# A change to a kernel

A Trainium2 kernel in Tile for eight cores. Each change is traced through the code before it is run; then its result is given, and at the end why.

## The reference

~~~python
import numpy as np
import jax
import jax.numpy as jnp
def _softmax(x, axis=-1):
    return jax.nn.softmax(x, axis=axis)
def _gelu(x):
    return jax.nn.gelu(x, approximate=True)
def _silu(x):
    return jax.nn.silu(x)
def _sigmoid(x):
    return jax.nn.sigmoid(x)
def _layernorm(x, axis=-1, eps=1e-05):
    m = jnp.mean(x, axis=axis, keepdims=True)
    v = jnp.var(x, axis=axis, keepdims=True)
    return (x - m) / jnp.sqrt(v + eps)
def _scatter_add(tgt, idx, src, axis=0):
    return tgt.at[idx].add(src)
def _segment_sum(src, seg, n):
    return jax.ops.segment_sum(src, seg, n)
kernel_name = 'mk_adj_resnorm_d2_adj_r2_0a8c50'
def setup_float32(seed: int=0):
    np.random.seed(seed)
    _w = jnp.asarray
    def _rec_inputs():
        import jax
        import jax.numpy as jnp
        _gk = jax.random.key(0)
        x = -0.0003482 + 1 * jax.random.normal(jax.random.fold_in(_gk, 1), (8, 1024, 512), jnp.float32)
        _a = jax.random.bernoulli(jax.random.fold_in(_gk, 2), 0.00390625, (8, 1024, 1024))
        _a = jnp.logical_or(_a, jnp.swapaxes(_a, -1, -2))
        _a = jnp.logical_or(_a, jnp.eye(1024, dtype=bool))
        _af = _a.astype(jnp.float32)
        _af = _af * jax.random.uniform(jax.random.fold_in(_gk, 3), (8, 1024, 1024), jnp.float32, 0.05, 0.999837)
        adj = _af
        return (x, adj)
    x, adj = _rec_inputs()
    def _L0_gnn_setup():
        import jax, jax.numpy as jnp
        import numpy as np
        B, K, D = (256, 36, 512)
        N_KERNELS = 4
        OUT_DIM = 512
        OUT_PER_KERNEL = OUT_DIM // N_KERNELS
        key = jax.random.key(0)
        k1, k2, k3, k4, k5 = jax.random.split(key, 5)
        neighbourhood_features = jax.random.normal(k1, (B, K, D), dtype=jnp.float32)
        region_relation_weights = jax.random.uniform(k2, (B, K, K), dtype=jnp.float32)
        mean_relation = jax.random.uniform(k3, (N_KERNELS,), dtype=jnp.float32)
        precision_relation = jax.random.uniform(k4, (N_KERNELS,), dtype=jnp.float32)
        bound = 1.0 / np.sqrt(D)
        W = jax.random.uniform(k5, (N_KERNELS, OUT_PER_KERNEL, D), dtype=jnp.float32, minval=-bound, maxval=bound)
        return {'neighbourhood_features': neighbourhood_features, 'region_relation_weights': region_relation_weights, 'mean_relation': mean_relation, 'precision_relation': precision_relation, 'W': W}
    _L0_gnn_all = _L0_gnn_setup()
    _L0_gnn_in = {k: v for k, v in _L0_gnn_all.items() if k in ('mean_relation', 'precision_relation', 'W')}
    del _L0_gnn_all
    def _L1_gnn_setup():
        import jax, jax.numpy as jnp
        import numpy as np
        B, N, H, E = (64, 256, 512, 4)
        BN_EPS = 1e-05
        key = jax.random.key(0)
        ks = jax.random.split(key, 6)
        x = jax.random.normal(ks[0], (B, N, H), dtype=jnp.float32)
        adj = jax.random.uniform(ks[1], (B, N, N), dtype=jnp.float32)
        stdv = 1.0 / np.sqrt(H)
        expert_w = jax.random.uniform(ks[2], (E, H, H), minval=-stdv, maxval=stdv, dtype=jnp.float32)
        r_std = 1.0 / np.sqrt(H)
        router_w = jax.random.uniform(ks[3], (H, E), minval=-r_std, maxval=r_std, dtype=jnp.float32)
        router_b = jax.random.uniform(ks[4], (E,), minval=-r_std, maxval=r_std, dtype=jnp.float32)
        bn_gamma = jnp.ones((E, H), dtype=jnp.float32)
        bn_beta = jnp.zeros((E, H), dtype=jnp.float32)
        return {'x': x, 'adj': adj, 'router_w': router_w, 'router_b': router_b, 'expert_w': expert_w, 'bn_gamma': bn_gamma, 'bn_beta': bn_beta}
    _L1_gnn_all = _L1_gnn_setup()
    _L1_gnn_in = {k: v for k, v in _L1_gnn_all.items() if k in ('router_w', 'router_b', 'expert_w', 'bn_gamma', 'bn_beta')}
    del _L1_gnn_all
    return {'x': x, 'adj': adj, 'L0_gnn_mean_relation': _L0_gnn_in['mean_relation'], 'L0_gnn_precision_relation': _L0_gnn_in['precision_relation'], 'L0_gnn_W': _L0_gnn_in['W'], 'L1_gnn_router_w': _L1_gnn_in['router_w'], 'L1_gnn_router_b': _L1_gnn_in['router_b'], 'L1_gnn_expert_w': _L1_gnn_in['expert_w'], 'L1_gnn_bn_gamma': _L1_gnn_in['bn_gamma'], 'L1_gnn_bn_beta': _L1_gnn_in['bn_beta']}
def reference_float32(x, adj, L0_gnn_mean_relation, L0_gnn_precision_relation, L0_gnn_W, L1_gnn_router_w, L1_gnn_router_b, L1_gnn_expert_w, L1_gnn_bn_gamma, L1_gnn_bn_beta):
    import jax
    import jax.numpy as jnp
    def _L0_gnn_ref(neighbourhood_features, region_relation_weights, mean_relation, precision_relation, W):
        import jax, jax.numpy as jnp
        import numpy as np
        B, K, D = (256, 36, 512)
        N_KERNELS = 4
        OUT_DIM = 512
        OUT_PER_KERNEL = OUT_DIM // N_KERNELS
        b, k, d = neighbourhood_features.shape
        diff = (region_relation_weights[..., None] - mean_relation) ** 2
        w = jnp.exp(-0.5 * diff / (1e-14 + precision_relation ** 2))
        w = w / jnp.sum(w, axis=-1, keepdims=True)
        ws = jnp.sum(w, axis=2)
        weighted = ws[..., None] * neighbourhood_features[:, :, None, :]
        out = jnp.einsum('bknd,nod->bkno', weighted, W)
        return out.reshape(b, k, -1)
    def _L1_gnn_ref(x, adj, router_w, router_b, expert_w, bn_gamma, bn_beta):
        import jax, jax.numpy as jnp
        import numpy as np
        B, N, H, E = (64, 256, 512, 4)
        BN_EPS = 1e-05
        scores = x.mean(axis=1) @ router_w + router_b
        top1 = jnp.argmax(scores, axis=-1)
        n_exp = expert_w.shape[0]
        W = expert_w[top1]
        support = jnp.einsum('bnh,bhk->bnk', x, W)
        out = jnp.einsum('bnm,bmk->bnk', adj, support)
        s = jax.ops.segment_sum(out.sum(axis=1), top1, num_segments=n_exp)
        ss = jax.ops.segment_sum((out * out).sum(axis=1), top1, num_segments=n_exp)
        cnt = jax.ops.segment_sum(jnp.ones_like(top1, dtype=out.dtype), top1, num_segments=n_exp) * out.shape[1]
        cnt = jnp.maximum(cnt, 1.0)[:, None]
        mean = s / cnt
        var = ss / cnt - mean * mean
        m = mean[top1][:, None, :]
        inv = jax.lax.rsqrt(var[top1][:, None, :] + BN_EPS)
        y = (out - m) * inv * bn_gamma[top1][:, None, :] + bn_beta[top1][:, None, :]
        return jax.nn.relu(y)
    x = _layernorm(x + _L0_gnn_ref(x, adj, L0_gnn_mean_relation, L0_gnn_precision_relation, L0_gnn_W), axis=-1)
    x = _layernorm(x + _L1_gnn_ref(x, adj, L1_gnn_router_w, L1_gnn_router_b, L1_gnn_expert_w, L1_gnn_bn_gamma, L1_gnn_bn_beta), axis=-1)
    return x
_drawn_inputs = setup_float32
def setup_float32(seed=0):
    import zlib
    import numpy as np
    out = dict(_drawn_inputs(seed))
    spreads = {'L1_gnn_bn_gamma': (1.0, 0.2), 'L1_gnn_bn_beta': (0.0, 0.1)}
    factors = {}
    for name, (base, spread) in spreads.items():
        noise = np.random.default_rng([zlib.crc32(name.encode()), seed]).standard_normal(out[name].shape)
        drawn = base * np.exp(spread * noise) if base else spread * noise
        out[name] = jnp.asarray(drawn.astype(out[name].dtype))
    for name, factor in factors.items():
        out[name] = (out[name] * factor).astype(out[name].dtype)
    return out
def setup_inputs():
    return {k: jnp.asarray(v).astype(jnp.bfloat16) for k, v in setup_float32(0).items()}
def reference(**inputs):
    out = reference_float32(**{k: v.astype(jnp.float32) for k, v in inputs.items()})
    return jax.tree.map(lambda v: v.astype(jnp.bfloat16), out)
~~~

## The kernel

This version passes the check below.

~~~python
from contextlib import ExitStack
import concourse.bass as bass
import concourse.tile as tile
from concourse import mybir
from concourse.masks import make_identity
from concourse.libnrt import PhysicalAddress
from concourse.replica_groups import (
    get_dma_mask_from_physical,
    logical_to_physical_core_id,
)
BF = mybir.dt.bfloat16
F32 = mybir.dt.float32
I32 = mybir.dt.int32
U16 = mybir.dt.uint16
A = mybir.ActivationFunctionType
OP = mybir.AluOpType
AX = mybir.AxisListType
ET = mybir.EngineType
CORES = ("core_a", "core_b", "hbm")
def input_shard_spec():
    return {"x": (CORES, None, None), "adj": (CORES, None, None)}
def rsqrt_newton(nc, pool, v, y, n, iters, tag):
    t = pool.tile([128, n], F32, name="nr_t" + tag)
    nc.vector.tensor_scalar(y.bitcast(I32), v.bitcast(I32), -0.5, float(0x5F3759DF), op0=OP.mult, op1=OP.add)
    for _ in range(iters):
        nc.vector.tensor_mul(t[:], y, y)
        nc.vector.scalar_tensor_tensor(t[:], t[:], -0.5, v, op0=OP.mult, op1=OP.mult)
        nc.vector.scalar_tensor_tensor(y, t[:], 1.5, y, op0=OP.add, op1=OP.mult)
def kernel(tc, ins, outs):
    nc = tc.nc
    x, adj, out = ins["x"], ins["adj"], outs[0]
    with (
        nc.allow_low_precision("bf16 pipeline"),
        tc.sbuf_pool(name="const", bufs=1) as cp,
        tc.sbuf_pool(name="big", bufs=1) as bp,
        tc.sbuf_pool(name="tiny", bufs=2) as tp,
        tc.psum_pool(name="pd", bufs=2) as pd,
        tc.psum_pool(name="pu", bufs=1) as pup,
        tc.psum_pool(name="ps", bufs=1) as psm,
        tc.psum_pool(name="pm", bufs=4) as pm,
        ExitStack() as ctx,
        ExitStack() as order,
    ):
        adjT = bp.tile([128, 8, 1024], BF, name="adjT")
        wT = cp.tile([128, 4, 512], BF, name="wT")
        xT = bp.tile([128, 4, 1024], BF, name="xT")
        xs = bp.tile([128, 8, 512], BF, name="xs")
        ew = bp.tile([128, 4, 4, 512], BF, name="ew")
        mp = cp.tile([128, 8], BF, name="mp")
        nc.scalar.dma_start(out=mp[:, 0:4], in_=ins["L0_gnn_mean_relation"][:].partition_broadcast(128))
        nc.scalar.dma_start(out=mp[:, 4:8], in_=ins["L0_gnn_precision_relation"][:].partition_broadcast(128))
        def load_adjT(c):
            nc.sync.dma_start_transpose(
                out=adjT[:, :, c * 128 : (c + 1) * 128], in_=adj[0, c * 128 : (c + 1) * 128, :]
            )
        load_adjT(0)
        load_adjT(1)
        nc.sync.dma_start_transpose(out=wT[:], in_=ins["L0_gnn_W"][:, :, :].rearrange("n o d -> (n o) d"))
        nc.sync.dma_start_transpose(out=xT[:, :, 0:512], in_=x[0, 0:512, :])
        nc.sync.dma_start(out=xs[:], in_=x[0, :, :].rearrange("(c p) d -> p c d", p=128))
        load_adjT(2)
        nc.sync.dma_start_transpose(out=xT[:, :, 512:1024], in_=x[0, 512:1024, :])
        for c in range(3, 8):
            load_adjT(c)
        rw = cp.tile([128, 4, 4], BF, name="rw")
        nc.sync.dma_start(out=rw[:], in_=ins["L1_gnn_router_w"][:, :].rearrange("(b p) e -> p b e", p=128))
        rb = cp.tile([128, 4], BF, name="rb")
        nc.sync.dma_start(out=rb[:], in_=ins["L1_gnn_router_b"][:].partition_broadcast(128))
        gbn = cp.tile([32, 128], BF, name="gbn")
        nc.sync.dma_start(out=gbn[0:16, :], in_=ins["L1_gnn_bn_gamma"][:, :].rearrange("e (b p) -> (e b) p", p=128))
        nc.sync.dma_start(out=gbn[16:32, :], in_=ins["L1_gnn_bn_beta"][:, :].rearrange("e (b p) -> (e b) p", p=128))
        for e in range(4):
            nc.sync.dma_start(
                out=ew[:, e], in_=ins["L1_gnn_expert_w"][e, :, :].rearrange("(b p) k -> p b k", p=128)
            )
        ident = cp.tile([128, 128], BF, name="ident")
        make_identity(nc, ident[:])
        identf = cp.tile([128, 128], F32, name="identf")
        make_identity(nc, identf[:])
        ones = cp.tile([128, 1], BF, name="ones")
        nc.gpsimd.memset(ones[:], 1.0)
        onesf = cp.tile([128, 128], F32, name="onesf")
        nc.gpsimd.memset(onesf[:], 1.0)
        eps = cp.tile([128, 1], F32, name="eps")
        nc.gpsimd.memset(eps[:], 1e-5)
        io4 = cp.tile([128, 4], F32, name="io4")
        for e in range(4):
            nc.gpsimd.memset(io4[:, e : e + 1], float(e - 4))
        sc = cp.tile([128, 4], F32, name="sc")
        p2 = cp.tile([128, 4], F32, name="p2")
        nc.vector.tensor_mul(p2[:], mp[:, 4:8], mp[:, 4:8])
        nc.vector.tensor_scalar(p2[:], p2[:], 1e-14, 2.0, op0=OP.add, op1=OP.mult)
        rsqrt_newton(nc, cp, p2[:], sc[:], 4, 3, "sc")
        bi = cp.tile([128, 4], F32, name="bi")
        nc.vector.scalar_tensor_tensor(bi[:], sc[:], -1.0, mp[:, 0:4], op0=OP.mult, op1=OP.mult)
        x1 = bp.tile([128, 8, 512], BF, name="x1")
        xw = bp.tile([128, 8, 4, 128], BF, name="xw")
        pcs = psm.tile([128, 8, 4], F32, name="pcs")
        delta = cp.tile([64, 8], F32, name="delta")
        rwf = cp.tile([128, 4, 5], F32, name="rwf")
        cs5 = cp.tile([128, 5], F32, name="cs5")
        gb = cp.tile([128, 2, 4, 4], F32, name="gb")
        PX = {}
        def make_xw(c):
            px = pm.tile([128, 4, 128], F32, name="pm")
            for d in range(4):
                nc.tensor.matmul(
                    px[:], lhsT=xT[:, d, c * 128 : (c + 1) * 128], rhs=wT[:, d, :], start=(d == 0), stop=(d == 3)
                )
            PX[c] = px
        def evac_xw(c):
            nc.scalar.activation(xw[:, c], PX[c][:], A.Copy)
        def late_constants():
            nc.vector.tensor_reduce(
                delta[:], identf[0:64, 0:64].rearrange("p (r c) -> p c r", c=8), axis=AX.X, op=OP.add
            )
            nc.vector.tensor_scalar(rwf[:, :, 0:4], rw[:].rearrange("p b e -> p e b"), 1.0 / 1024.0, None, op0=OP.mult)
            nc.vector.tensor_scalar(rwf[:, :, 4], rb[:], 1.0 / 128.0, None, op0=OP.mult)
            nc.vector.memset(cs5[:], 1.0)
        order.enter_context(tc.manual_schedule(engines={ET.Activation, ET.DVE, ET.PE, ET.Pool}))
        with tc.sbuf_pool(name="rot", bufs=2) as rp:
            E, S01, S23, Y0, T, MV, Y, NB, PU, DG = ({} for _ in range(10))
            def views(tile, cs, c):
                return tile[..., (c - cs[0]) * 128 : (c - cs[0] + 1) * 128]
            def derf(cs):
                w = 128 * len(cs)
                e = rp.tile([128, 4, 8, w], BF, name="e", bufs=3, padded_shape=[128, 4, 8, 256])
                src = adjT[:, :, cs[0] * 128 : cs[0] * 128 + w]
                for c in cs:
                    E[c] = views(e, cs, c)
                    for d, nm in ((S01, "s01"), (S23, "s23"), (Y0, "y0"), (T, "t")):
                        d[c] = rp.tile([128, 8, 128], BF, name=nm, bufs=3)
                halves = [(0, 4), (4, 8)] if cs == (7,) else [(0, 8)]
                for lo, hi in halves:
                    for n in range(4):
                        nc.scalar.activation(
                            e[:, n, lo:hi], src[:, lo:hi], A.Derivative_Erf, bias=bi[:, n : n + 1], scale=sc[:, n : n + 1]
                        )
                        if cs != (7,) and n == 1:
                            for c in cs:
                                nc.gpsimd.tensor_add(S01[c][:], E[c][:, 0], E[c][:, 1])
                if cs != (7,):
                    for c in cs:
                        nc.gpsimd.tensor_add(S23[c][:], E[c][:, 2], E[c][:, 3])
            def s_add(c, lo=0, hi=8):
                if c == 7:
                    nc.vector.tensor_add(S01[c][:, lo:hi], E[c][:, 0, lo:hi], E[c][:, 1, lo:hi])
                    nc.vector.tensor_add(S01[c][:, lo:hi], S01[c][:, lo:hi], E[c][:, 2, lo:hi])
                    nc.vector.tensor_add(S01[c][:, lo:hi], S01[c][:, lo:hi], E[c][:, 3, lo:hi])
                else:
                    nc.vector.tensor_add(S01[c][:], S01[c][:], S23[c][:])
            def n_y0(c, lo=0, hi=8):
                nc.vector.tensor_scalar(
                    Y0[c][:, lo:hi].bitcast(U16), S01[c][:, lo:hi].bitcast(U16), -1.0, 32499.0, op0=OP.mult, op1=OP.add
                )
            def n_t(c, lo, hi):
                nc.vector.tensor_mul(T[c][:, lo:hi], S01[c][:, lo:hi], Y0[c][:, lo:hi])
            def n_u(c, lo=0, hi=8):
                nc.vector.tensor_scalar(T[c][:, lo:hi], T[c][:, lo:hi], -1.0, 2.0005, op0=OP.mult, op1=OP.add)
            def n_r(c, lo, hi):
                nc.vector.tensor_mul(Y0[c][:, lo:hi], Y0[c][:, lo:hi], T[c][:, lo:hi])
            def diag(c, lo=0, hi=8):
                if lo == 0:
                    DG[c] = pd.tile([128, 4, 128], F32, name="pg")
                for b in range(lo, hi):
                    nc.tensor.matmul(
                        DG[c][:], lhsT=Y0[c][:, b, :], rhs=E[c][:, :, b, :], start=(b == 0), stop=(b == 7)
                    )
            def dmask(c):
                dg = rp.tile([128, 4, 128], BF, name="dg")
                nc.vector.tensor_mul(dg[:], DG[c][:], ident[:].unsqueeze(1).to_broadcast([128, 4, 128]))
                pu = pup.tile([128, 512], F32, name="pu")
                PU[c] = pu
                nc.tensor.matmul(pu[:], lhsT=ident[:], rhs=xs[:, c, :], start=True, stop=False, skip_group_check=True)
                for n in range(4):
                    nc.tensor.matmul(
                        pu[:, n * 128 : (n + 1) * 128], lhsT=dg[:, n], rhs=xw[:, c, n],
                        start=False, stop=(n == 3), skip_group_check=True,
                    )
            def stats(c):
                st = tp.tile([128, 6], F32, name="st")
                MV[c] = tp.tile([128, 2], F32, name="mv")
                nc.vector.bn_stats(st[:], PU[c][:])
                nc.vector.bn_aggr(MV[c][:], st[:])
            def rstd_ops(c):
                v = tp.tile([128, 1], F32, name="v")
                t = tp.tile([128, 1], F32, name="nt")
                y = Y[c] = tp.tile([128, 1], F32, name="y")
                nb = NB[c] = tp.tile([128, 1], F32, name="nb")
                mv = MV[c]
                ops = [
                    lambda: nc.vector.tensor_scalar(v[:], mv[:, 1:2], 1e-5, None, op0=OP.add),
                    lambda: nc.vector.tensor_scalar(
                        y[:].bitcast(I32), v[:].bitcast(I32), -0.5, float(0x5F3759DF), op0=OP.mult, op1=OP.add
                    ),
                ]
                for _ in range(2):
                    ops += [
                        lambda: nc.vector.scalar_tensor_tensor(t[:], y[:], y[:], v[:], op0=OP.mult, op1=OP.mult),
                        lambda: nc.vector.tensor_scalar(t[:], t[:], -0.5, 1.5, op0=OP.mult, op1=OP.add),
                        lambda: nc.vector.tensor_mul(y[:], y[:], t[:]),
                    ]
                ops.append(
                    lambda: nc.vector.scalar_tensor_tensor(nb[:], mv[:, 0:1], -1.0, y[:], op0=OP.mult, op1=OP.mult)
                )
                return ops
            def norm(c):
                nc.scalar.activation(x1[:, c, :], PU[c][:], A.Identity, bias=NB[c][:], scale=Y[c][:])
            def after_norm(c):
                for h in range(4):
                    nc.tensor.matmul(
                        pcs[:, c, h : h + 1], lhsT=x1[:, c, h * 128 : (h + 1) * 128], rhs=ones[:], start=True, stop=True
                    )
                for h in range(4):
                    nc.tensor.matmul(
                        pz0[h][:], lhsT=x1[:, c, h * 128 : (h + 1) * 128], rhs=adjT[:, c, 0:512],
                        start=(c == 0), stop=(c == 7),
                    )
            def step(c):
                ops = []
                def some(k):
                    for _ in range(min(k, len(ops))):
                        ops.pop(0)()
                s_add(c)
                if c >= 2:
                    stats(c - 2)
                n_y0(c)
                if c >= 2:
                    ops += rstd_ops(c - 2)
                some(1)
                n_t(c, 0, 4)
                some(1)
                n_t(c, 4, 8)
                some(1)
                n_u(c, 0, 4)
                some(1)
                n_u(c, 4, 8)
                some(1)
                n_r(c, 0, 4)
                some(1)
                n_r(c, 4, 8)
                some(1)
                if c >= 1:
                    dmask(c - 1)
                some(9)
                diag(c)
            for c in range(4):
                make_xw(c)
            derf((0,))
            derf((1,))
            for c in range(4):
                evac_xw(c)
            for c in range(4, 8):
                make_xw(c)
            step(0)
            derf((2,))
            for c in range(4, 8):
                evac_xw(c)
            pz0 = [pm.tile([128, 512], F32, name="pm") for _ in range(4)]
            step(1)
            derf((3,))
            step(2)
            norm(0)
            after_norm(0)
            derf((4,))
            step(3)
            norm(1)
            after_norm(1)
            derf((5,))
            step(4)
            norm(2)
            after_norm(2)
            derf((6,))
            late_constants()
            step(5)
            norm(3)
            after_norm(3)
            derf((7,))
            nc.scalar.preload_act_table_set("natural_log_exp_and_others")
            step(6)
            norm(4)
            after_norm(4)
            ops = []
            for lo in (0, 4):
                s_add(7, lo, lo + 4)
                if lo == 0:
                    stats(5)
                    ops = rstd_ops(5)
                else:
                    dmask(6)
                for f in (n_y0, n_t, n_u, n_r):
                    f(7, lo, lo + 4)
                    if ops:
                        ops.pop(0)()
                diag(7, lo, lo + 4)
                if lo == 0:
                    while ops:
                        ops.pop(0)()
                    norm(5)
                    after_norm(5)
            for c in (6, 7):
                if c == 7:
                    dmask(7)
                stats(c)
                y = Y[c] = tp.tile([128, 1], F32, name="y")
                nb = NB[c] = tp.tile([128, 1], F32, name="nb")
                nc.scalar.activation(y[:], MV[c][:, 1:2], A.Ln, bias=eps[:])
                nc.scalar.activation(y[:], y[:], A.Exp, scale=-0.5)
                nc.vector.scalar_tensor_tensor(nb[:], MV[c][:, 0:1], -1.0, y[:], op0=OP.mult, op1=OP.mult)
                norm(c)
                after_norm(c)
        lp = ctx.enter_context(tc.sbuf_pool(name="late", bufs=1))
        nc.vector.tensor_reduce(cs5[:, 0:4], pcs[:].rearrange("p c h -> p h c"), axis=AX.X, op=OP.add)
        prod = tp.tile([128, 4, 5], F32, name="prod")
        nc.vector.tensor_mul(prod[:], rwf[:], cs5[:].unsqueeze(1).to_broadcast([128, 4, 5]))
        part = tp.tile([128, 4], F32, name="part")
        nc.vector.tensor_reduce(part[:], prod[:], axis=AX.X, op=OP.add)
        psc = pd.tile([128, 4, 128], F32, name="pg")
        nc.tensor.matmul(psc[:, 0, 0:4], lhsT=onesf[:], rhs=part[:], start=True, stop=True)
        mx = tp.tile([128, 1], F32, name="mx")
        nc.vector.tensor_reduce(mx[:], psc[:, 0, 0:4], axis=AX.X, op=OP.max)
        cand = tp.tile([128, 4], F32, name="cand")
        nc.vector.scalar_tensor_tensor(cand[:], psc[:, 0, 0:4], mx[:], io4[:], op0=OP.is_equal, op1=OP.mult)
        t1 = tp.tile([128, 1], F32, name="t1")
        nc.vector.tensor_reduce(t1[:], cand[:], axis=AX.X, op=OP.min)
        t1i = tp.tile([128, 1], I32, name="t1i")
        nc.vector.tensor_scalar(t1i[:], t1[:], 4.0, None, op0=OP.add)
        oh = cp.tile([128, 4], F32, name="oh")
        nc.vector.tensor_scalar(oh[:], io4[:], t1[:], None, op0=OP.is_equal)
        zT = lp.tile([128, 4, 1024], BF, name="zT")
        oT = lp.tile([128, 4, 1024], BF, name="oT")
        bst = cp.tile([128, 4, 12], F32, name="bst")
        def evac(i, dst, src):
            if i % 2:
                nc.vector.tensor_copy(dst, src)
            else:
                nc.scalar.activation(dst, src, A.Copy)
        for nh in range(2):
            for h in range(4):
                if nh == 0:
                    pz = pz0[h]
                else:
                    pz = pm.tile([128, 512], F32, name="pm")
                    for m in range(8):
                        nc.tensor.matmul(
                            pz[:],
                            lhsT=x1[:, m, h * 128 : (h + 1) * 128],
                            rhs=adjT[:, m, 512:1024],
                            start=(m == 0),
                            stop=(m == 7),
                        )
                evac(h, zT[:, h, nh * 512 : (nh + 1) * 512], pz[:])
        pgb = pd.tile([128, 1024], BF, name="pg")
        nc.tensor.transpose(pgb[:, 0:32], gbn[:], ident[0:32, 0:32])
        nc.vector.tensor_copy(gb[:].rearrange("p g e b -> p (g e b)"), pgb[:, 0:32])
        reg = nc.tensor.value_load(t1i[0:1, 0:1], min_val=0, max_val=3)
        gbs = cp.tile([128, 2, 4], F32, name="gbs")
        gbt = tp.tile([128, 2, 4, 4], F32, name="gbt")
        nc.vector.tensor_mul(
            gbt[:],
            gb[:].rearrange("p g e b -> p g b e"),
            oh[:].unsqueeze(1).unsqueeze(1).to_broadcast([128, 2, 4, 4]),
        )
        nc.vector.tensor_reduce(gbs[:], gbt[:], axis=AX.X, op=OP.add)
        for nh in range(2):
            for k in range(4):
                po = pm.tile([128, 512], F32, name="pm")
                for h in range(4):
                    nc.tensor.matmul(
                        po[:],
                        lhsT=ew[:, bass.ds(reg, 1), h, k * 128 : (k + 1) * 128].rearrange("p e k -> p (e k)"),
                        rhs=zT[:, h, nh * 512 : (nh + 1) * 512],
                        start=(h == 0),
                        stop=(h == 3),
                    )
                nc.vector.bn_stats(bst[:, k, nh * 6 : nh * 6 + 6], po[:])
                nc.scalar.activation(oT[:, k, nh * 512 : (nh + 1) * 512], po[:], A.Copy)
        sts = cp.tile([128, 4, 2], F32, name="sts")
        for k in range(4):
            nc.vector.bn_aggr(sts[:, k, :], bst[:, k, :])
        msq = tp.tile([128, 4], F32, name="msq")
        nc.vector.tensor_mul(msq[:], sts[:, :, 0], sts[:, :, 0])
        nc.vector.tensor_add(sts[:, :, 1], sts[:, :, 1], msq[:])
        pst = pd.tile([128, 4, 128], F32, name="pg")
        nc.tensor.transpose(pst[0:8, 0, :], sts[:].rearrange("p k s -> p (k s)"), identf[:])
        pay = cp.tile([8, 132], F32, name="pay")
        nc.vector.tensor_copy(pay[:, 128:132], oh[0:8, :])
        nc.vector.tensor_copy(pay[:, 0:128], pst[0:8, 0, :])
        recv = lp.tile([64, 132], F32, name="recv")
        with tc.collective(replica_groups=[list(range(8))], shared_outs=[recv[:]], sems=1) as cc:
            inc = cc.remote_dma_broadcast_einops(recv[:], pay[:], remote_sem=cc.sems[0], repeat="R p c -> S (R p) c")
            cc.wait_inc(cc.sems[0], inc, acquire=[recv[:]])
        mt = tp.tile([64, 4], F32, name="mt")
        match = tp.tile([64, 1], F32, name="match")
        nc.vector.scalar_tensor_tensor(
            mt[:], recv[:, 128:132], 1.0, oh[0:64, :], op0=OP.mult, op1=OP.mult, accum_out=match[:]
        )
        sel = tp.tile([64, 9], F32, name="sel")
        nc.vector.tensor_scalar(sel[:, 0:8], delta[:], match[:], None, op0=OP.mult)
        pcnt = psm.tile([128, 8, 4], F32, name="pcs")[:, 0, 0:1]
        nc.tensor.matmul(pcnt, lhsT=onesf[0:64, :], rhs=match[:], start=True, stop=True)
        ptot = pd.tile([128, 4, 128], F32, name="pg")
        nc.tensor.matmul(ptot[:, 0, 0:8], lhsT=recv[:, 0:128], rhs=sel[:, 0:8], start=True, stop=True)
        rc = tp.tile([128, 1], F32, name="rc")
        nc.vector.tensor_scalar(rc[:], pcnt, 0.125, 1.0 / 1024.0, op0=OP.mult, op1=OP.max)
        nc.vector.reciprocal(rc[:], rc[:])
        tot = tp.tile([128, 4, 2], F32, name="tot")
        nc.vector.tensor_scalar(tot[:].rearrange("p k s -> p (k s)"), ptot[:, 0, 0:8], rc[:], None, op0=OP.mult)
        bv = tp.tile([128, 4], F32, name="bv")
        nc.vector.tensor_mul(bv[:], tot[:, :, 0], tot[:, :, 0])
        nc.vector.tensor_sub(bv[:], tot[:, :, 1], bv[:])
        bs = cp.tile([128, 4], F32, name="bs")
        nc.scalar.activation(bs[:], bv[:], A.Ln, bias=eps[:])
        nc.scalar.activation(bs[:], bs[:], A.Exp, scale=-0.5)
        nc.vector.tensor_mul(bs[:], bs[:], gbs[:, 0, :])
        bb = cp.tile([128, 4], F32, name="bb")
        nc.vector.tensor_mul(bb[:], tot[:, :, 0], bs[:])
        nc.vector.tensor_sub(bb[:], gbs[:, 1, :], bb[:])
        yT = lp.tile([128, 4, 1024], BF, name="yT")
        yo = lp.tile([128, 8, 512], BF, name="yo")
        gath = lp.tile([128, 8, 8, 512], BF, name="gath")
        for bl in [(0,), (1,), (2, 3), (4, 5), (6, 7)]:
            w = len(bl)
            lo, hi = bl[0] * 128, (bl[-1] + 1) * 128
            for k in range(4):
                if w == 1 and k % 2:
                    nc.vector.tensor_scalar(
                        yT[:, k, lo:hi], oT[:, k, lo:hi], bs[:, k : k + 1], bb[:, k : k + 1], op0=OP.mult, op1=OP.add
                    )
                    nc.vector.tensor_scalar(yT[:, k, lo:hi], yT[:, k, lo:hi], 0.0, None, op0=OP.max)
                else:
                    nc.scalar.activation(
                        yT[:, k, lo:hi], oT[:, k, lo:hi], A.Relu, bias=bb[:, k : k + 1], scale=bs[:, k : k + 1]
                    )
            fmv = tp.tile([128, w, 2], F32, name="fmv%d" % w)
            prs = []
            for i, b in enumerate(bl):
                pr = pm.tile([128, 512], F32, name="pm")
                nc.tensor.matmul(pr[:], lhsT=ident[:], rhs=x1[:, b, :], start=True, stop=False, skip_group_check=True)
                for k in range(4):
                    nc.tensor.matmul(
                        pr[:, k * 128 : (k + 1) * 128],
                        lhsT=yT[:, k, b * 128 : (b + 1) * 128],
                        rhs=ident[:],
                        start=False,
                        stop=(k == 3),
                        skip_group_check=True,
                    )
                fst = tp.tile([128, 6], F32, name="fst")
                nc.vector.bn_stats(fst[:], pr[:])
                nc.vector.bn_aggr(fmv[:, i, :], fst[:])
                prs.append(pr)
            fy = tp.tile([128, w], F32, name="fy%d" % w)
            nc.scalar.activation(fy[:], fmv[:, :, 1], A.Ln, bias=eps[:])
            nc.scalar.activation(fy[:], fy[:], A.Exp, scale=-0.5)
            fb = tp.tile([128, w], F32, name="fb%d" % w)
            nc.vector.scalar_tensor_tensor(fb[:], fmv[:, :, 0], -1.0, fy[:], op0=OP.mult, op1=OP.mult)
            for i, b in enumerate(bl):
                if i == 0:
                    nc.vector.tensor_scalar(
                        yo[:, b, :], prs[i][:], fy[:, i : i + 1], fb[:, i : i + 1], op0=OP.mult, op1=OP.add
                    )
                else:
                    nc.scalar.activation(
                        yo[:, b, :], prs[i][:], A.Identity, bias=fb[:, i : i + 1], scale=fy[:, i : i + 1]
                    )
        order.close()
        out_v = out[:, :, :].rearrange("r (b p) d -> p r b d", p=128)
        with tc.collective(replica_groups=[list(range(8))], shared_outs=[gath[:]], sems=8) as cc:
            for arm in tc.SwitchCoreId([ET.Pool, ET.SP], n=128):
                rank = arm.logical % 8
                phys = logical_to_physical_core_id(arm.logical - rank, arm.node_id_4)
                if rank == 0:
                    inc = 0
                    for r in range(1, 8):
                        p = logical_to_physical_core_id(arm.logical + r, arm.node_id_4)
                        inc += bin(get_dma_mask_from_physical(p, phys)).count("1")
                    cc.wait_entry_barrier(synchronizes=[gath[:, 0:1]])
                    for b in range(8):
                        cc.wait_inc(cc.sems[b], inc, acquire=[gath[:, 1:8, b, :]])
                    nc.sync.dma_start(out=out_v[:, 0, 0, :], in_=yo[:, 0, :])
                    for b in range(8):
                        if b < 7:
                            nc.sync.dma_start(out=out_v[:, 0, b + 1, :], in_=yo[:, b + 1, :])
                        nc.sync.dma_start(out=out_v[:, 1:8, b, :], in_=gath[:, 1:8, b, :])
                else:
                    pa = PhysicalAddress.from_phys(phys, node_id=arm.node_id_4)
                    mask = get_dma_mask_from_physical(arm.pa.phys, phys)
                    for b in range(8):
                        cc.remote_dma(
                            gath[:, rank, b, :],
                            yo[:, b, :],
                            remote_sem=cc.sems[b],
                            pid=pa.pnc,
                            routing_id=pa.rid,
                            dma_engine_mask=mask,
                        )
~~~

## The check

Each version is built for the chip and then run in the instruction-level simulator with its race detector on. The run must end, and the outputs must be finite and agree with the reference within bounds. A version can fail by a data race, a semaphore race, a deadlock, NaN or inf, wrong values, a read of memory that it has not written, or a refusal by the build. The simulator fills memory that was never written with NaN and refuses most reads of bytes that still belong to an earlier tile. Tile gives a tile its slot at its first write; tiles of one tag take their slots in the order in which the code first writes them, while other ready work may be reordered; a deadlock over slots is found when the kernel is built.

## Change 1, to the kernel above

~~~diff
--- before.py
+++ after.py
@@ -1,3 +1,4 @@
+import math
 from contextlib import ExitStack
 import concourse.bass as bass
 import concourse.tile as tile
@@ -35,8 +36,7 @@
         tc.sbuf_pool(name="big", bufs=1) as bp,
         tc.sbuf_pool(name="tiny", bufs=2) as tp,
         tc.psum_pool(name="pd", bufs=2) as pd,
-        tc.psum_pool(name="pu", bufs=1) as pup,
-        tc.psum_pool(name="ps", bufs=1) as psm,
+        tc.psum_pool(name="pu", bufs=2) as pup,
         tc.psum_pool(name="pm", bufs=4) as pm,
         ExitStack() as ctx,
         ExitStack() as order,
@@ -83,6 +83,8 @@
         nc.gpsimd.memset(onesf[:], 1.0)
         eps = cp.tile([128, 1], F32, name="eps")
         nc.gpsimd.memset(eps[:], 1e-5)
+        lnb = cp.tile([128, 1], F32, name="lnb")
+        nc.gpsimd.memset(lnb[:], 61.0 * math.log(2.0))
         io4 = cp.tile([128, 4], F32, name="io4")
         for e in range(4):
             nc.gpsimd.memset(io4[:, e : e + 1], float(e - 4))
@@ -95,7 +97,6 @@
         nc.vector.scalar_tensor_tensor(bi[:], sc[:], -1.0, mp[:, 0:4], op0=OP.mult, op1=OP.mult)
         x1 = bp.tile([128, 8, 512], BF, name="x1")
         xw = bp.tile([128, 8, 4, 128], BF, name="xw")
-        pcs = psm.tile([128, 8, 4], F32, name="pcs")
         delta = cp.tile([64, 8], F32, name="delta")
         rwf = cp.tile([128, 4, 5], F32, name="rwf")
         cs5 = cp.tile([128, 5], F32, name="cs5")
@@ -122,7 +123,7 @@
             E, S01, S23, Y0, T, MV, Y, NB, PU, DG = ({} for _ in range(10))
             def views(tile, cs, c):
                 return tile[..., (c - cs[0]) * 128 : (c - cs[0] + 1) * 128]
-            def derf(cs):
+            def derf(cs, mid=None):
                 w = 128 * len(cs)
                 e = rp.tile([128, 4, 8, w], BF, name="e", bufs=3, padded_shape=[128, 4, 8, 256])
                 src = adjT[:, :, cs[0] * 128 : cs[0] * 128 + w]
@@ -130,25 +131,24 @@
                     E[c] = views(e, cs, c)
                     for d, nm in ((S01, "s01"), (S23, "s23"), (Y0, "y0"), (T, "t")):
                         d[c] = rp.tile([128, 8, 128], BF, name=nm, bufs=3)
-                halves = [(0, 4), (4, 8)] if cs == (7,) else [(0, 8)]
+                halves = [(0, 8)]
                 for lo, hi in halves:
                     for n in range(4):
                         nc.scalar.activation(
                             e[:, n, lo:hi], src[:, lo:hi], A.Derivative_Erf, bias=bi[:, n : n + 1], scale=sc[:, n : n + 1]
                         )
-                        if cs != (7,) and n == 1:
+                        if n == 1:
                             for c in cs:
                                 nc.gpsimd.tensor_add(S01[c][:], E[c][:, 0], E[c][:, 1])
+                            if mid is not None:
+                                norm(mid)
                 if cs != (7,):
                     for c in cs:
                         nc.gpsimd.tensor_add(S23[c][:], E[c][:, 2], E[c][:, 3])
-            def s_add(c, lo=0, hi=8):
+            def s_add(c):
                 if c == 7:
-                    nc.vector.tensor_add(S01[c][:, lo:hi], E[c][:, 0, lo:hi], E[c][:, 1, lo:hi])
-                    nc.vector.tensor_add(S01[c][:, lo:hi], S01[c][:, lo:hi], E[c][:, 2, lo:hi])
-                    nc.vector.tensor_add(S01[c][:, lo:hi], S01[c][:, lo:hi], E[c][:, 3, lo:hi])
-                else:
-                    nc.vector.tensor_add(S01[c][:], S01[c][:], S23[c][:])
+                    nc.vector.tensor_add(S23[c][:], E[c][:, 2], E[c][:, 3])
+                nc.vector.tensor_add(S01[c][:], S01[c][:], S23[c][:])
             def n_y0(c, lo=0, hi=8):
                 nc.vector.tensor_scalar(
                     Y0[c][:, lo:hi].bitcast(U16), S01[c][:, lo:hi].bitcast(U16), -1.0, 32499.0, op0=OP.mult, op1=OP.add
@@ -206,11 +206,16 @@
                 return ops
             def norm(c):
                 nc.scalar.activation(x1[:, c, :], PU[c][:], A.Identity, bias=NB[c][:], scale=Y[c][:])
+            def colsum(cs, col):
+                for h in range(4):
+                    for c in cs:
+                        nc.tensor.matmul(
+                            PCS[0][:, col + h : col + h + 1], lhsT=x1[:, c, h * 128 : (h + 1) * 128], rhs=ones[:],
+                            start=(c == cs[0]), stop=(c == cs[-1]),
+                        )
             def after_norm(c):
-                for h in range(4):
-                    nc.tensor.matmul(
-                        pcs[:, c, h : h + 1], lhsT=x1[:, c, h * 128 : (h + 1) * 128], rhs=ones[:], start=True, stop=True
-                    )
+                if c == 7:
+                    colsum([7], 4)
                 for h in range(4):
                     nc.tensor.matmul(
                         pz0[h][:], lhsT=x1[:, c, h * 128 : (h + 1) * 128], rhs=adjT[:, c, 0:512],
@@ -240,6 +245,8 @@
                 some(1)
                 n_r(c, 4, 8)
                 some(1)
+                if c == 6:
+                    s_add(7)
                 if c >= 1:
                     dmask(c - 1)
                 some(9)
@@ -260,57 +267,52 @@
             step(1)
             derf((3,))
             step(2)
-            norm(0)
+            derf((4,), mid=0)
+            step(3)
             after_norm(0)
-            derf((4,))
-            step(3)
-            norm(1)
+            derf((5,), mid=1)
+            step(4)
             after_norm(1)
-            derf((5,))
-            step(4)
-            norm(2)
-            after_norm(2)
-            derf((6,))
+            derf((6,), mid=2)
             late_constants()
             step(5)
-            norm(3)
-            after_norm(3)
-            derf((7,))
+            after_norm(2)
+            derf((7,), mid=3)
             nc.scalar.preload_act_table_set("natural_log_exp_and_others")
             step(6)
-            norm(4)
+            after_norm(3)
+            L7 = rp.tile([128, 8, 128], F32, name="L7", bufs=1)
+            nc.scalar.activation(L7[:], S01[7][:], A.Ln, scale=float(2.0**61))
+            for lo in (0, 4):
+                nc.scalar.activation(
+                    Y0[7][:, lo : lo + 4], L7[:, lo : lo + 4], A.Exp, scale=-1.0, bias=lnb[:]
+                )
+                if lo == 0:
+                    norm(4)
+            stats(5)
+            dmask(6)
+            diag(7)
             after_norm(4)
-            ops = []
-            for lo in (0, 4):
-                s_add(7, lo, lo + 4)
-                if lo == 0:
-                    stats(5)
-                    ops = rstd_ops(5)
-                else:
-                    dmask(6)
-                for f in (n_y0, n_t, n_u, n_r):
-                    f(7, lo, lo + 4)
-                    if ops:
-                        ops.pop(0)()
-                diag(7, lo, lo + 4)
-                if lo == 0:
-                    while ops:
-                        ops.pop(0)()
-                    norm(5)
-                    after_norm(5)
-            for c in (6, 7):
-                if c == 7:
-                    dmask(7)
-                stats(c)
+            def finish(c):
                 y = Y[c] = tp.tile([128, 1], F32, name="y")
                 nb = NB[c] = tp.tile([128, 1], F32, name="nb")
                 nc.scalar.activation(y[:], MV[c][:, 1:2], A.Ln, bias=eps[:])
                 nc.scalar.activation(y[:], y[:], A.Exp, scale=-0.5)
                 nc.vector.scalar_tensor_tensor(nb[:], MV[c][:, 0:1], -1.0, y[:], op0=OP.mult, op1=OP.mult)
                 norm(c)
-                after_norm(c)
+            finish(5)
+            dmask(7)
+            PCS = [pd.tile([128, 8], F32, name="pg", padded_shape=[128, 512])]
+            after_norm(5)
+            stats(6)
+            stats(7)
+            finish(6)
+            finish(7)
+            after_norm(6)
+            colsum(list(range(7)), 0)
+            after_norm(7)
         lp = ctx.enter_context(tc.sbuf_pool(name="late", bufs=1))
-        nc.vector.tensor_reduce(cs5[:, 0:4], pcs[:].rearrange("p c h -> p h c"), axis=AX.X, op=OP.add)
+        nc.vector.tensor_reduce(cs5[:, 0:4], PCS[0][:].rearrange("p (a h) -> p h a", a=2), axis=AX.X, op=OP.add)
         prod = tp.tile([128, 4, 5], F32, name="prod")
         nc.vector.tensor_mul(prod[:], rwf[:], cs5[:].unsqueeze(1).to_broadcast([128, 4, 5]))
         part = tp.tile([128, 4], F32, name="part")
@@ -397,7 +399,7 @@
         )
         sel = tp.tile([64, 9], F32, name="sel")
         nc.vector.tensor_scalar(sel[:, 0:8], delta[:], match[:], None, op0=OP.mult)
-        pcnt = psm.tile([128, 8, 4], F32, name="pcs")[:, 0, 0:1]
+        pcnt = pup.tile([128, 512], F32, name="pu")[:, 0:1]
         nc.tensor.matmul(pcnt, lhsT=onesf[0:64, :], rhs=match[:], start=True, stop=True)
         ptot = pd.tile([128, 4, 128], F32, name="pg")
         nc.tensor.matmul(ptot[:, 0, 0:8], lhsT=recv[:, 0:128], rhs=sel[:, 0:8], start=True, stop=True)
~~~

### Trace

1. Hunks in order.
 - `import math` is added.
 - Pool `pu` goes from 1 to 2 buffers; pool `ps` and the `pcs` tile are dropped.
 - `lnb`, a [128,1] F32 constant, is added.
 - `derf` gains `mid`, loses the halves for column 7, and adds S01[7] on Pool.
 - `s_add` loses lo/hi, and S23[7] is now made on DVE.
 - `colsum` writes `PCS[0]`, which uses tag `pg`.
 - `step(6)` gains `s_add(7)`.
 - Norms 0 to 3 move inside the next `derf`.
 - Block 7 gets its reciprocal from Ln and Exp through `L7`.
 - The tail is reordered with `finish`.
 - The `cs5` reduce reads `PCS[0]`, and `pcnt` moves to tag `pu`.

2. PSUM banks. `pd` 2 + `pu` 2 + `pm` 4 = 8, where before it was 2+1+1+4 = 8. Each padded tile is at most 2 KiB ([128,512] F32), and the Trainium skill's PSUM page gives 8 banks of 2 KiB. It fits exactly.

3. SBUF. `L7` is 8·128·4 = 4096 B in `rot`. That pool becomes 49152 (e) + 24576 (s01, s23, y0, t) + 2048 (dg) + 4096 = 79872 B. `big` holds 65536 B and the constants under 10 KiB, so the sum stays far below 208 KiB. `late` opens only after `rot` closes.

4. Names. `colsum` uses `PCS`, which is bound later in `kernel`. Only `after_norm(7)` and the explicit `colsum(list(range(7)), 0)` call it, both after `PCS = [pd.tile(...)]`. `norm` is defined before the first `derf(..., mid=0)` call. Every remaining `s_add` call passes only c. Names resolve.

5. Can the `pu` tag hang with two slots?
 - dmask(0) is in step 1 and dmask(1) in step 2.
 - dmask(2), in step 3, needs PU[0] released by `norm(0)`, which is issued in `derf((4,), mid=0)` before step 3. That norm needs Y[0], NB[0] from `rstd_ops(0)` in step 2, earlier still.
 - Middle trip: dmask(4), in step 5, needs norm(2), in derf(6); its Y[2] comes from step 4.
 - dmask(5), in step 6, needs norm(3) from derf(7).
 - dmask(6) needs norm(4), emitted between the two Exp pieces just ahead.
 - dmask(7) needs norm(5), inside `finish(5)` just ahead.
 - `pcnt` takes the slot of PU[6], released by norm(6).
 Each release precedes the write that needs it in code order.

6. Could ACT and DVE block each other around step 6? ACT runs derf(7) n=0, 1, norm(3), n=2, 3, the preload, Ln on S01[7], Exp low, norm(4), Exp high. DVE's `s_add(7)` waits for derf(7), whose norm(3) waits only on step 5. norm(4) waits on the nine `rstd_ops(4)` drained by `some(9)`; these follow `s_add(7)` and the dmask(5) multiply. That multiply wants DG[5], from diag(5) in step 5. PE's dmask(5) matmuls wait for norm(3), already ahead on ACT. No arc returns to its start.

7. The rot slots with 3 buffers. E[7] reuses E[4], last read by diag(4) in step 4. S01[7], now written on Pool, reuses S01[4], last read by step 4. S23[7] is first written by DVE in `s_add(7)`, and S23[4] was last read in `s_add(4)`. Y0[7] is first written by the Exp, reusing Y0[4]. T[7] is made but never written; a tile gets its slot only at its first write, so it holds nothing and nothing reads it.

8. Is every byte of the new block-7 path written before it is read? `e[:, n, 0:8]` is full for n=0..3. S01[7] is E0+E1 on Pool, S23[7] is E2+E3 on DVE, and the sum covers all 8 blocks. `L7` covers all 8, and the two Exps cover 0:4 and 4:8. `diag(7)` with its defaults runs b=0..7, with start at 0 and stop at 7, allocating DG[7] since lo==0. DG[7] takes the slot of DG[5], whose last read is the dmask(5) multiply in step 6.

9. Values of the reciprocal: exp(61 ln 2 − ln(S·2^61)) = 1/S. Each Derivative_Erf is at most 2/√π ≈ 1.13, so S ≤ 4.52 and S·2^61 ≤ about 1.04e19 < 2^64. The logarithm is near 43, where an fp32 step is about 4e-6, well under bf16's grain. Could S be zero, giving inf and then NaN? That needs every kernel's |a−μ|/σ above about 13, so all four uniform precisions would have to be very small or the means far off. The reference, which divides by the same sum, would be ill-conditioned too. The drawn values are not printed, so a small doubt remains. Ln and Exp share `natural_log_exp_and_others`, as the Trainium skill's ScalarE page states, and the preload precedes them.

10. Tail small tiles with two buffers. MV[6] reuses MV[4] (read in step 6); MV[7] reuses MV[5], read by `finish(5)` before `stats(7)`. Y[6] reuses Y[4], freed by norm(4); Y[7] reuses Y[5], freed by norm(5). nb(6) sits behind stats(7) on DVE, and stats(7) waits for PE dmask(7), which waits for norm(5). norm(5) needs only nb(5), ahead of all of these. It drains.

11. `PCS` in tag `pg`: first writes run DG[6], DG[7], PCS, psc, pgb. PCS takes the slot of DG[6] after the dmask(6) multiply; psc takes that of DG[7] after the dmask(7) multiply; pgb follows the `cs5` reduce. PE order at the tail is dmask(7), after_norm(5), after_norm(6), colsum(0..6), then colsum([7], 4).

12. Does one column group spoil another's bits? Loop h is outer and c inner: column 0 takes c=0 with start through c=6 with stop, then column 1 starts. The PSUM page says `first_mm` clears the bits over the bank, not the data, and earlier columns are already finished. Columns 4..7 are single matmuls. All 8 columns are written, and `p (a h) -> p h a` with a=2 adds h and 4+h, equal to the old sum over c. The four pz0 groups are separate banks and accumulate in order c=0..7, since after_norm still runs 0 through 7.

13. Moved reads of x1: after_norm(0) now follows step 3, while norm(0) is in derf(4). colsum over 0..6 follows norm(6), and after_norm(7) follows norm(7). Engine crossings are Tile's semaphores. `lnb` is a full memset on Pool, used as a [128,1] ACT bias; Pool touches no PSUM in its new add.

14. Weighing: no fault was found. The riskiest new access is the delayed norm(c) holding a `pu` bank; `derf((4,), mid=0)` standing before `step(3)` closes it. The residual doubt is the numeric range of Ln and builder treatment of the padded PCS tile. The forecast is that the version should pass.

Verdict before the run: it passes the check (chance of passing: 87 in 100).

### Result

The version passed the check.

## Why change 1 passed

A near version gave wrong values:

~~~text
AssertionError: relative error 2.565861e-01 > 2e-2
assert 0.2565861049433081 < 0.02
~~~

From that version to this one:

~~~diff
--- before.py
+++ after.py
@@ -207,14 +207,14 @@
             def norm(c):
                 nc.scalar.activation(x1[:, c, :], PU[c][:], A.Identity, bias=NB[c][:], scale=Y[c][:])
-            def colsum(cs):
-                for c in cs:
-                    for h in range(4):
+            def colsum(cs, col):
+                for h in range(4):
+                    for c in cs:
                         nc.tensor.matmul(
-                            PCS[0][:, h : h + 1], lhsT=x1[:, c, h * 128 : (h + 1) * 128], rhs=ones[:],
-                            start=(c == 0), stop=(c == 7), skip_group_check=True,
+                            PCS[0][:, col + h : col + h + 1], lhsT=x1[:, c, h * 128 : (h + 1) * 128], rhs=ones[:],
+                            start=(c == cs[0]), stop=(c == cs[-1]),
                         )
             def after_norm(c):
                 if c == 7:
-                    colsum(range(7, 8))
+                    colsum([7], 4)
                 for h in range(4):
                     nc.tensor.matmul(
@@ -303,5 +303,5 @@
             finish(5)
             dmask(7)
-            PCS = [pd.tile([128, 4], F32, name="pg", padded_shape=[128, 512])]
+            PCS = [pd.tile([128, 8], F32, name="pg", padded_shape=[128, 512])]
             after_norm(5)
             stats(6)
@@ -310,8 +310,8 @@
             finish(7)
             after_norm(6)
-            colsum(range(7))
+            colsum(list(range(7)), 0)
             after_norm(7)
         lp = ctx.enter_context(tc.sbuf_pool(name="late", bufs=1))
-        nc.vector.tensor_copy(cs5[:, 0:4], PCS[0][:])
+        nc.vector.tensor_reduce(cs5[:, 0:4], PCS[0][:].rearrange("p (a h) -> p h a", a=2), axis=AX.X, op=OP.add)
         prod = tp.tile([128, 4, 5], F32, name="prod")
         nc.vector.tensor_mul(prod[:], rwf[:], cs5[:].unsqueeze(1).to_broadcast([128, 4, 5]))
~~~

The easiest place to break was the router's column sums, which share one bank in `PCS[0]`. The deciding rule is on the Trainium skill's PSUM page: a starting matmul clears the written-bits, not the data, over the whole bank of the quadrants it writes; a later non-starting matmul overwrites where the bit is clear.

`for h in range(4):` outside `for c in cs:` keeps it right. Each column finishes c=0..6 before the next column's start clears its bit, and the finished data stays. Column block 7 goes to its own columns through `colsum([7], 4)`. Had it continued columns 0 to 2, their cleared bits would have made it overwrite.

The near version ran c outside h with `start=(c == 0)` on every column. At c=0 the starts of h=1, 2 and 3 cleared the bits of earlier columns. At c=1 columns 0, 1 and 2 therefore overwrote the c=0 term; only column 3 kept all eight terms. The wrong scores feed the top-1 choice, so a wrong expert is the likely source of `relative error 2.565861e-01`; the message names neither the columns nor an expert.

On a chip. No chip run of this version is shown, and a pass in the simulator leaves that open.

The trace in hindsight. The forecast was right. Step 12 decided it: it took the loop order and the bank-wide clearing together and reached the real risk, although step 14 ranked the delayed `norm(c)` as riskiest.

Step 6 is false in "the nine `rstd_ops(4)` drained by `some(9)`; these follow `s_add(7)`". Seven of the nine leave through the seven `some(1)` calls before `s_add(7)`; only the last two, a `tensor_mul` and the `nb` op, follow. The absence of a cycle is unaffected.

The pass settles, for this input, step 9's doubt about a zero sum and step 14's about the padded tile. Step 9 rested on drawn values that are not printed.

To carry over. When accumulation groups for several columns share one PSUM bank and the same quadrants, run the start flags in issue order: a group still open, or one to be continued later, loses its partial sum when another column's start clears the bank's bits on those quadrants. Finish each group before the next start, or give the late term its own columns.
